# A change to a kernel

A Trainium2 kernel in raw Bass. Each change is traced through the code before it is run; then its result is given, and at the end why.

## The inputs

From the reference program:

~~~python
kernel_name = 'mk_decoder_postln_d1_seqx_r8_eb2bc0'
~~~

The reference program's inputs, by name, type and shape:

~~~text
x: float32 [2, 256, 512]
ctx_4096: float32 [2, 512, 512]
L0_attn_w_attn: float32 [512, 1536]
L0_attn_b_attn: float32 [1536]
L0_attn_w_proj: float32 [512, 512]
L0_attn_b_proj: float32 [512]
L0_xattn_Wq: float32 [512, 4096]
L0_xattn_Wk: float32 [512, 1024]
L0_xattn_Wv: float32 [512, 1024]
L0_xattn_Wo: float32 [4096, 512]
L0_xattn_q_norm_w: float32 [128]
L0_xattn_k_norm_w: float32 [128]
L0_ffn_up: float32 [16, 32, 128]
L0_ffn_down: float32 [16, 128, 32]
L0_ffn_perm: int32 [512]
~~~

## The kernel

This version passes the check below. Parts that the changes do not touch are left out, as marked.

~~~python
from contextlib import ExitStack
import concourse.bass as bass
from concourse import mybir
P = 128
ALU = mybir.AluOpType
ACT = mybir.ActivationFunctionType
AX = mybir.AxisListType
F32 = mybir.dt.float32
F32R = mybir.dt.float32r
I32 = mybir.dt.int32
B, S, D = 2, 256, 512
TOK = B * S
TT = TOK // P
KT = D // P
# ... lines 15 to 34 left out
def f32(ap):
    return ap.bitcast(F32)
# ... lines 37 to 168 left out
            order += [("QM", (1, 1)), ("WL", 2), ("WL", 3)]
        order.append(("XM", j))
        if j > 0:
            order.append(("XI", j - 1))
        order.append(("XE", j))
    parts(1)
    order.append(("XI", UT - 1))
    parts(max(0, ROWS * PARTS - q))
    parts(4)
    order += [("XS", UT), ("XS", UT + 1)]
    parts(1)
    assert q == ROWS * PARTS + 5
    return order
def self_attention_and_keys(nc, d, k):
    with ExitStack() as ctx:
        t = Tensors(nc, ctx)
        xT_hi, xT_lo = k.x1_hi, k.x1_lo
        w_raw = k.wq_raw
        w_hi = t.sb("w_hi", [P, 4, KT, D], F32R)
        w_lo = t.sb("w_lo", [P, 4, KT, D], F32R)
        qT, kT_even, kT_odd, bias, s_sb, pT, cT_hi, cT_lo = k.of_first_stage
        SLOT = (0, 1, 2, 3, 0, 1, 2)
        ON_VECTOR, ON_POOL = (0, 1, 2, 3, 4, 5, 6, 8), (7,)
        padded = [v[:].rearrange("p t (g e) -> p t g e", e=2 * SA_DIM) for v in (k.q_sq, k.q)]
        NCOLS = 3 * KT + 2
        col_rows = t.sb("col_rows", [NCOLS, P])
        cols = t.sb("cols", [P, NCOLS])
        nw = t.sb("nw", [P, 1])
        even = t.sb("even", [P, 1])
        odd = t.sb("odd", [P, 1])
        even_bias = t.sb("even_bias", [P, KT])
        minus_half = k.minus_half
        c_raw, rel = k.k_raw0[:, 0:D], k.k_raw0[:, D:D + S]
        proj_bias = pT[:, 0, 0:2, :].rearrange("p i t -> p (i t)")[:, 0:D]
        nm = t.sb("nm_self", [P, 2, QUAD, 2])
        rsum = t.sb("rsum_self", [P, 2, QUAD, 2])
        rinv = t.sb("rinv_self", [P, 2, QUAD, 2])
        stats = t.sb("stats1", [P, TT, 6])
        mv = t.sb("mv1", [P, TT, 2])
        var = t.sb("var1", [P, TT])
        rstd = t.sb("rstd1", [P, TT])
        k_rows = t.sb("k_rows", [P, KVH, HD])
        k_sq = t.sb("k_sq", [P, KVH // 2, HD])
        k_ss = t.sb("k_ss", [P, KVH])
        k_ms = t.sb("k_ms", [P, KVH])
        k_inv = t.sb("k_inv", [P, KVH])
        kT_st = t.sb("kT_st", [P, KVH, P])
        v_st = t.sb("v_st", [P, KVH, HD])
        x, bank, ident = k.x, k.bank, k.ident
        bias_in, proj_bias_in = t.sem("bias_in"), t.sem("proj_bias_in")
        x_in = [t.sem(f"x_in{j}") for j in range(TT)]
        w_in = [t.sem(f"w_in{i}") for i in range(KT)]
        const, mask, zeros = t.sem("const_ready"), t.sem("mask_ready"), t.sem("zeros_ready")
        xt_ps, xt_hi, xt_lo = t.sem("xt_ps"), t.sem("xt_hi"), t.sem("xt_lo")
        w_his, w_los, late_los = t.sem("w_his"), t.sem("w_los"), t.sem("late_los")
# ... lines 224 to 249 left out
        before = {4: ("K", 0), 7: ("K", 3), 5: ("K", 1), 6: ("K", 2)}
        place, quad, rows_over = {("CT", 0): (1, None)}, 0, {}
        ring_uses = 0
        for what, a in ORDER:
            if what == "S":
                quad = a
            if what == "XT" and quad < NQ - 1:
                place[what, a] = 0, ("E", quad)
                rows_over[quad + 1] = a
                continue
# ... lines 260 to 264 left out
            else:
                continue
# ... lines 267 to 273 left out
            return place[what, a][0]
        def tokens(j):
            return slice(j * P, (j + 1) * P)
        def half_keys(p):
            return slice(p * HALF, (p + 1) * HALF)
        def first_tile(j):
            g, tt = j // 2, j % 2
            return g, tt, slice(tt * GRP + g, tt * GRP + g + 1)
        def rows_of(n):
            b, j = (n % B, n // B) if n < B * CT else ((n - B * CT) // LT, CT + (n - B * CT) % LT)
            return b * KTL + j
        def split_of(p, i):
            if p < 7:
                return w_hi[:, SLOT[p], i, :], w_lo[:, SLOT[p], i, :]
            return k.wq_hi[:, i, :], k.wq_lo[:, i, :]
        @block.sync
        def _(sp):
            def load_weights(p):
                name, g = (("w_attn", 2), ("w_attn", 0), ("w_attn", 1), ("Wk", 0), ("Wk", 1), ("Wv", 0), ("Wv", 1),
                           ("w_proj", 0), ("Wq", 0), ("Wq", 1))[p]
# ... lines 294 to 299 stand in the diff
                        sp.wait_ge(late_los, KT * ON_POOL.index(p - 1) + i + 1)
                    sp.dma_start(w_raw[:, i, :], d[name][i * P:(i + 1) * P, g * D:(g + 1) * D]).then_inc(w_in[i], 16)
            def load_context(n):
                if n >= 1:
                    sp.wait_ge(ct_ps, n)
                sp.dma_start(c_raw, d["ctx"][n % 2, n // 2 * P:(n // 2 + 1) * P, :]).then_inc(c_in, 16)
            load_weights(0)
            sp.dma_start(col_rows[0:3 * KT, :], d["b_attn"].rearrange("(m p) -> m p", p=P)).then_inc(bias_in, 16)
            sp.dma_start(col_rows[3 * KT:3 * KT + 1, :], d["q_norm"].rearrange("(a n) -> a n", a=1)).then_inc(bias_in, 16)
            sp.dma_start(col_rows[3 * KT + 1:NCOLS, :], d["k_norm"].rearrange("(a n) -> a n", a=1)).then_inc(bias_in, 16)
            load_weights(1)
            sp.dma_start(proj_bias, d["b_proj"].rearrange("(a n) -> a n", a=1).to_broadcast([P, D])).then_inc(proj_bias_in, 16)
            load_context(0)
            load_weights(2)
            for p in range(3, 7):
                load_weights(p)
            load_context(1)
            v_view = k.v_dram.rearrange("h p (n e) -> p h n e", e=HD)
            k_view = k.kT_dram.rearrange("h p (n e) -> p h n e", e=P)
            for n in range(ROWS):
# ... lines 320 to 340 left out
        def _(pool):
            nc.gpsimd.memset(ident[:], 0.0).then_inc(const, 1)
# ... lines 343 to 345 left out
            nc.gpsimd.affine_select(out=ident[:], in_=ident[:], compare_op=ALU.not_equal, fill=1.0, base=0,
# ... lines 347 to 351 left out
            pool.wait_ge(const, 4)
            def late_lo(p, i):
                pool.wait_ge(w_his, KT * p + i + 1)
                hi, lo = split_of(p, i)
                nc.gpsimd.tensor_tensor(lo, w_raw[:, i, :], f32(hi), ALU.subtract).then_inc(late_los, 1)
            def alibi(c, i):
                b, m, odds = QUADS[c]
                h = PER_TILE * m + 2 * i + odds
                if c >= 1:
                    pool.wait_ge(s_half, QUAD * (c - 1) + i + 1)
                    pool.wait_ge(s_out, QUAD * (c - 1) + i + 1)
                nc.gpsimd.tensor_scalar(bias[:, i, :], rel, -SLOPES[h], 1.0, ALU.mult, ALU.mult).then_inc(bias_made, 1)
            def normalise(c, half):
                pool.wait_ge(rinv_made, 2 * c + half + 1)
                for i in (2 * half, 2 * half + 1):
                    nc.gpsimd.tensor_scalar(s_sb[:, c % 2, i, 0:P], s_sb[:, c % 2, i, 0:P], rinv[:, c % 2, i, 0:1], 1.0,
                                            ALU.mult, ALU.mult).then_inc(norm_made, 1)
                    nc.gpsimd.tensor_scalar(s_sb[:, c % 2, i, P:3 * P], s_sb[:, c % 2, i, P:3 * P],
                                            rinv[:, c % 2, i, 1:2], 1.0, ALU.mult, ALU.mult).then_inc(norm_made, 1)
# ... lines 371 to 377 stand in the diff
                if what == "WP":
# ... lines 379 to 388 stand in the diff
                        g = r // 2 - 1
                        w = slice(GH * g, GH * (g + 1))
                        pool.wait_ge(kms_made, 2 * n + g + 1)
                        nc.gpsimd.tensor_tensor(k_inv[:, w], k_ms[:, w], minus_half[:, w], ALU.pow).then_inc(kinv_made, 1)
                        pool.wait_ge(kinv_made, 2 * n + g + 1)
                        nc.gpsimd.tensor_tensor(k_rows[:, w, :], k_rows[:, w, :], k_inv[:, w].rearrange("p (h a) -> p h a", a=1)
                                                .to_broadcast([P, GH, HD]), ALU.mult).then_inc(knrm_made, 1)
                elif what == "QM" and a[1] == 0:
                    pool.wait_ge(k.first_ms, a[0] + 1)
                    w = slice(2 * GRP * a[0], 2 * GRP * (a[0] + 1))
                    nc.gpsimd.tensor_tensor(k.q_inv[:, w], k.q_ms[:, w], minus_half[:, w], ALU.pow).then_inc(k.first_inv, 1)
                elif what == "WL":
                    pool.wait_ge(w_his, KT * 9 + a + 1)
                    nc.gpsimd.tensor_tensor(k.wq_lo[:, a, :], w_raw[:, a, :], f32(k.wq_hi[:, a, :]), ALU.subtract)\
                        .then_inc(k.wq_split, 1)
                elif what == "XI":
                    pool.wait_ge(k.rinv_made, a + 1)
                    nc.gpsimd.tensor_scalar(k.prob[:, a, :], k.prob[:, a, :], k.rinv[:, a:a + 1], 1.0, ALU.mult, ALU.mult)\
                        .then_inc(k.prob_made, 1)
                elif what == "LN":
# ... lines 409 to 412 left out
        def _(act):
            def weights_hi(p, i):
                act.wait_ge(w_in[i], 16 * (p + 1))
                nc.scalar.activation(split_of(p, i)[0], w_raw[:, i, :], ACT.Copy).then_inc(w_his, 1)
            def context_hi(n):
                act.wait_ge(ct_ps, n + 1)
                nc.scalar.activation(cT_hi[:, n % 2, :, :], bank[:, bank_of("CT", n), :].rearrange("p (k t) -> p k t", k=KT),
                                     ACT.Copy).then_inc(ct_hi, 1)
# ... lines 421 to 427 left out
            def attention_hi(n):
                b, m, _ = QUADS[2 * n]
                act.wait_ge(o_ps, n + 1)
                nc.scalar.activation(xT_hi[:, m, b * S:(b + 1) * S], bank[:, bank_of("PV", n), 0:S], ACT.Identity,
                                     bias=cols[:, 2 * KT + m:2 * KT + m + 1]).then_inc(at_hi, 1)
            def keys_transposed(n, g):
# ... lines 434 to 436 left out
                nc.scalar.activation(kT_st[:, GH * g:GH * (g + 1), :].rearrange("p h e -> p (h e)"),
                                     bank[:, bank_of("KT", (n, g)), :], ACT.Copy, scale=nw[:]).then_inc(kt_out, 1)
            def part(n, r):
                if r == 0 and n >= 1:
                    act.wait_ge(g_ps, 4 * n)
                    if n >= 2:
                        act.wait_ge(v_store, 16 * (n - 1))
                    nc.scalar.activation(v_st[:, GH:KVH, :].rearrange("p h e -> p (h e)"),
                                         bank[:, bank_of("part", (n - 1, 6)), :], ACT.Copy).then_inc(vg_late, 1)
            def copy_keys(n, g):
                w = slice(GH * g, GH * (g + 1))
                act.wait_ge(g_ps, 4 * n + g + 1)
                if n >= 1:
                    act.wait_ge(kt_ps, 2 * n + g - 1)
                nc.scalar.activation(k_rows[:, w, :].rearrange("p h e -> p (h e)"),
                                     bank[:, bank_of("part", (n, 2 * g)), :], ACT.Copy).then_inc(kg_out, 1)
                act.wait_ge(kg_out, 2 * n + g + 1)
                if 2 * n + g >= 1:
                    act.wait_ge(kss_made, 2 * n + g)
                nc.scalar.activation(k_sq[:], k_rows[:, w, :], ACT.Square).then_inc(ksq_made, 1)
            def take_values_of(j):
                act.wait_ge(v_ps, j + 1)
                for odds in range(2):
                    lanes = slice(odds * SA_DIM, (odds + 1) * SA_DIM)
# ... lines 461 to 468 stand in the diff
            for i in range(KT):
                weights_hi(1, i)
            act.wait_ge(zeros, 2)
            for j in range(TT):
                take_values_of(j)
            act.wait_ge(col_ps, 1)
            nc.scalar.activation(cols[:], bank[:, 0, 0:NCOLS], ACT.Copy).then_inc(col_out, 1)
            act.wait_ge(col_out, 1)
            def queries_of(m):
                act.wait_ge(qk_ps, m + 1)
                nc.scalar.activation(qT[:, m, :], bank[:, 4 + m, :], ACT.Identity, bias=cols[:, m:m + 1])\
                    .then_inc(q_out, 1)
            def keys_of(m):
                act.wait_ge(qk_ps, KT + m + 1)
                nc.scalar.activation(kT_even[:, m, :], bank[:, 4 + m, :], ACT.Identity, bias=even_bias[:, m:m + 1],
                                     scale=even[:]).then_inc(k_out, 1)
            for i in range(KT):
                weights_hi(2, i)
            queries_of(0)
            queries_of(1)
            weights_hi(3, 0)
            weights_hi(3, 1)
            queries_of(2)
            weights_hi(3, 2)
            weights_hi(3, 3)
            weights_hi(4, 0)
            queries_of(3)
            context_hi(0)
            for i in range(1, KT):
                weights_hi(4, i)
            act.wait_ge(nw_made, 2)
            keys_of(0)
            weights_hi(5, 0)
            weights_hi(5, 1)
            keys_of(1)
            weights_hi(5, 2)
            weights_hi(5, 3)
            keys_of(2)
            keys_of(3)
            for what, a in ORDER:
# ... lines 509 to 514 left out
                elif what == "W":
                    if a == 8:
                        act.wait_ge(y_ps, TT)
                    for i in range(KT):
                        weights_hi(a, i)
                elif what == "WH6":
                    weights_hi(6, a)
                elif what == "WP":
                    weights_hi(7, a)
                elif what == "WH":
                    act.wait_ge(q_ps, TT)
                    weights_hi(9, a)
# ... lines 527 to 532 left out
                elif what == "XT":
                    act.wait_ge(x1t_ps, a + 1)
                    nc.scalar.activation(xT_hi[:, :, tokens(a)],
                                         bank[:, bank_of("XT", a), :].rearrange("p (k t) -> p k t", k=KT), ACT.Copy)\
                        .then_inc(x1t_hi, 1)
                elif what == "Q":
                    act.wait_ge(q_ps, a + 1)
                    nc.scalar.activation(k.q[:, a, :], bank[:, a, :], ACT.Copy).then_inc(q_rows_out, 1)
                elif what == "QT":
                    act.wait_ge(k.ring_full, a + 1)
                    nc.scalar.activation(k.qT_hi[:, :, tokens(a)],
                                         bank[:, bank_of("QT", a), :].rearrange("p (g t) -> p g t", g=GRP), ACT.Copy)\
                        .then_inc(k.qt_his, 1)
                elif what == "KS":
                    act.wait_ge(k.k_in[0], 16)
                    for p in range(2):
                        nc.scalar.activation(k.k_hi[:, 0, half_keys(p)], k.k_raw0[:, half_keys(p)], ACT.Copy)\
# ... lines 550 to 557 left out
        def _(dve):
# ... lines 559 to 565 left out
            def early_lo(p, i):
                dve.wait_ge(w_his, KT * p + i + 1)
                hi, lo = split_of(p, i)
                nc.vector.tensor_tensor(lo, w_raw[:, i, :], f32(hi), ALU.subtract).then_inc(w_los, 1)
            def context_lo(n):
                dve.wait_ge(ct_hi, n + 1)
                nc.vector.tensor_tensor(cT_lo[:, n % 2, :, :], bank[:, bank_of("CT", n), :].rearrange("p (k t) -> p k t", k=KT),
                                        f32(cT_hi[:, n % 2, :, :]), ALU.subtract).then_inc(ct_lo, 1)
# ... lines 574 to 582 left out
            def reciprocals(c, half):
                dve.wait_ge(p_made, 2 * QUAD * c + QUAD * (half + 1))
                w = slice(2 * half, 2 * half + 2)
# ... lines 586 to 591 left out
            def attention_lo(n):
                b, m, _ = QUADS[2 * n]
                w = slice(b * S, (b + 1) * S)
                dve.wait_ge(at_hi, n + 1)
                nc.vector.scalar_tensor_tensor(out=xT_lo[:, m, w], in0=bank[:, bank_of("PV", n), 0:S],
                                               scalar=cols[:, 2 * KT + m:2 * KT + m + 1], in1=f32(xT_hi[:, m, w]),
                                               op0=ALU.add, op1=ALU.subtract).then_inc(at_lo, 1)
            def take_values(n):
                dve.wait_ge(g_ps, 4 * n + 3)
                if n >= 1:
                    dve.wait_ge(v_store, 16 * n)
                nc.vector.tensor_copy(v_st[:, 0:GH, :].rearrange("p h e -> p (h e)"),
                                      bank[:, bank_of("part", (n, 4)), :]).then_inc(vg_out, 1)
            def part(n, r):
                if n == ROWS:
                    return
                if r in (3, 5):
                    g = r // 2 - 1
                    dve.wait_ge(ksq_made, 2 * n + g + 1)
                    nc.vector.tensor_reduce(k_ss[:, GH * g:GH * (g + 1)], k_sq[:], AX.X, ALU.add).then_inc(kss_made, 1)
                    w = slice(GH * g, GH * (g + 1))
                    dve.wait_ge(kss_made, 2 * n + g + 1)
# ... lines 614 to 621 stand in the diff
            for i in range(KT):
                early_lo(1, i)
            def odd_keys(m):
                dve.wait_ge(qk_ps, KT + m + 1)
                dve.wait_ge(k_out, m + 1)
                nc.vector.tensor_scalar(kT_odd[:, m, :], bank[:, 4 + m, :], cols[:, KT + m:KT + m + 1],
                                        odd[:], ALU.add, ALU.mult).then_inc(k_odd_out, 1)
            for i in range(KT):
                early_lo(2, i)
            dve.wait_ge(col_out, 1)
            nc.vector.tensor_tensor(nw[:], cols[:, 3 * KT:3 * KT + 1], cols[:, 3 * KT + 1:NCOLS], ALU.mult)\
                .then_inc(nw_made, 1)
            dve.wait_ge(mask, 7)
            nc.vector.tensor_scalar(even_bias[:], cols[:, KT:2 * KT], even[:], None, ALU.mult).then_inc(nw_made, 1)
            for i in range(KT):
                early_lo(3, i)
            early_lo(4, 0)
            context_lo(0)
            for i in range(1, KT):
                early_lo(4, i)
            odd_keys(0)
            early_lo(5, 0)
            early_lo(5, 1)
            odd_keys(1)
            early_lo(5, 2)
            early_lo(5, 3)
            odd_keys(2)
            odd_keys(3)
            for what, a in ORDER:
                if what == "W" and a in ON_VECTOR:
                    for i in range(KT):
                        early_lo(a, i)
                elif what == "WL6":
                    early_lo(6, a)
# ... lines 656 to 677 left out
                elif what == "XL":
                    dve.wait_ge(x1t_hi, a + 1)
                    nc.vector.tensor_tensor(xT_lo[:, :, tokens(a)],
                                            bank[:, bank_of("XT", a), :].rearrange("p (k t) -> p k t", k=KT),
                                            f32(xT_hi[:, :, tokens(a)]), ALU.subtract).then_inc(x1t_lo, 1)
                elif what == "X1":
                    dve.wait_ge(rstd_made, a + 1)
                    nc.vector.tensor_scalar(x[:, a, :], x[:, a, :], mv[:, a, 0:1], rstd[:, a:a + 1],
                                            ALU.subtract, ALU.mult).then_inc(x1_made, 1)
                elif what == "QT":
                    dve.wait_ge(k.qt_his, a + 1)
                    nc.vector.tensor_tensor(k.qT_lo[:, :, tokens(a)],
                                            bank[:, bank_of("QT", a), :].rearrange("p (g t) -> p g t", g=GRP),
                                            f32(k.qT_hi[:, :, tokens(a)]), ALU.subtract).then_inc(k.ring_out, 1)
                elif what == "QM":
                    half, step = a
                    w = slice(2 * GRP * half, 2 * GRP * (half + 1))
                    if step == 0:
                        dve.wait_ge(ss_part, 2 * GRP * (half + 1))
                        nc.vector.tensor_scalar(k.q_ms[:, w], k.q_ss[:, w], 1.0 / HD, RMS_EPS, ALU.mult, ALU.add)\
                            .then_inc(k.first_ms, 1)
                    else:
                        dve.wait_ge(k.first_inv, half + 1)
                        nc.vector.tensor_scalar(k.q_rms[:, w], k.q_inv[:, w], X_SCALE, None, ALU.mult).then_inc(k.first_rms, 1)
                        dve.wait_ge(k.first_rms, half + 1)
                elif what == "KS":
                    for p in range(2):
                        dve.wait_ge(k.first_hi, p + 1)
                        nc.vector.tensor_tensor(k.k_lo[:, 0, half_keys(p)], k.k_raw0[:, half_keys(p)],
                                                f32(k.k_hi[:, 0, half_keys(p)]), ALU.subtract).then_inc(k.k_split, 1)
# ... lines 708 to 717 left out
                elif what == "Q":
                    dve.wait_ge(q_rows_out, a + 1)
                    for g in range(GRP):
                        w = slice(g * HD, (g + 1) * HD)
# ... lines 722 to 726 left out
        def _(pe):
# ... lines 728 to 742 left out
                elif held == "XT":
                    pe.wait_ge(x1t_lo, i + 1)
                elif held == "QT":
                    pe.wait_ge(k.ring_out, i + 1)
                elif held == "Y":
                    pe.wait_ge(y_sum, i[0] + 1)
                elif i[1] < 4:
                    pe.wait_ge(kg_out, 2 * i[0] + i[1] // 2 + 1)
                elif i[1] == 4:
                    pe.wait_ge(vg_out, i[0] + 1)
                else:
                    pe.wait_ge(vg_late, i[0] + 1)
            def context_transposes(n):
                pe.wait_ge(c_in, 16 * (n + 1))
                if n > 0:
                    drained("CT", n)
                for i in range(KT):
                    last = nc.tensor.transpose(bank[:, bank_of("CT", n), tokens(i)], c_raw[:, tokens(i)], ident[:])
                last.then_inc(ct_ps, 1)
            def row_transposes(j):
# ... lines 763 to 771 stand in the diff
                if i == KT - 1:
# ... lines 773 to 780 stand in the diff
            row_transposes(3)
            for i, j in ((0, 2), (1, 2), (2, 0), (2, 1), (2, 2), (0, 3), (1, 3), (2, 3)):
                values(i, j)
            for j in range(TT):
                values(KT - 1, j)
            pe.wait_ge(bias_in, 48)
            nc.tensor.transpose(bank[:, 0, 0:NCOLS], col_rows[:], ident[0:NCOLS, 0:NCOLS]).then_inc(col_ps, 1)
            for m in range(2 * KT):
                if m == KT:
                    context_transposes(0)
                if m < KT:
                    pe.wait_ge(v_out, 2 * (m + 1))
                else:
                    pe.wait_ge(q_out, m - KT + 1)
                w = tokens(m % KT)
                for i in range(KT):
                    if m % KT == 0:
                        pe.wait_ge(w_los, KT + m + i + 1)
                    last = three_passes(nc, bank[:, 4 + m % KT, :], w_hi[:, 1 + m // KT, i, w], w_lo[:, 1 + m // KT, i, w],
                                        xT_hi[:, i, :], xT_lo[:, i, :], i == 0, i == KT - 1)
                last.then_inc(qk_ps, 1)
            def scores(c):
# ... lines 803 to 814 left out
                for qt in range(LT):
                    for i in range(QUAD):
                        r = slice(32 * i, 32 * (i + 1))
# ... lines 818 to 822 left out
            def transposes(c, i):
                pe.wait_ge(norm_made, 2 * (QUAD * c + i + 1))
                drained("T", (c, i))
                for j in range(3):
                    last = nc.tensor.transpose(bank[:, bank_of("T", (c, i)), tokens(j)], s_sb[:, c % 2, i, tokens(j)], ident[:])
# ... lines 828 to 841 left out
            def key_transposes(n, g):
                pe.wait_ge(knrm_made, 2 * n + g + 1)
                drained("KT", (n, g))
                for h in range(GH):
                    last = nc.tensor.transpose(bank[:, bank_of("KT", (n, g)), tokens(h)], k_rows[:, GH * g + h, :], ident[:])
                last.then_inc(kt_ps, 1)
            def part(n, r):
                if n == ROWS:
                    return
                if r % 2 == 0:
# ... lines 852 to 854 left out
                    elif n == 0:
                        pe.wait_ge(w_los, KT * (ON_VECTOR.index(3 + r // 2) + 1))
# ... lines 857 to 860 left out
                else:
                    if r == 0:
                        pe.wait_ge(x1t_lo, n - B * CT + 1)
                    w = tokens(n - B * CT)
                    rows_hi, rows_lo = xT_hi[:, :, w], xT_lo[:, :, w]
                slot = SLOT[3 + r // 2]
                for i in range(2 * (r % 2), 2 * (r % 2) + 2):
                    last = three_passes(nc, bank[:, bank_of("part", (n, r)), :], rows_hi[:, i, :], rows_lo[:, i, :],
                                        w_hi[:, slot, i, :], w_lo[:, slot, i, :], i == 0, i == KT - 1)
                if r % 2:
                    last.then_inc(g_ps, 1)
            for what, a in ORDER:
# ... lines 873 to 884 left out
                elif what == "Y":
                    j, half = a
                    if half == 0:
# ... lines 888 to 890 left out
                    for i in (2 * half, 2 * half + 1):
                        last = three_passes(nc, bank[:, bank_of("Y", j), :], xT_hi[:, i, tokens(j)], xT_lo[:, i, tokens(j)],
                                            k.wq_hi[:, i, :], k.wq_lo[:, i, :], i == 0, i == KT - 1)
                    if half:
                        last.then_inc(y_ps, 1)
                elif what == "XT":
                    pe.wait_ge(x1_made, a + 1)
                    drained("XT", a)
                    for i in range(KT):
                        last = nc.tensor.transpose(bank[:, bank_of("XT", a), tokens(i)], x[:, a, i * P:(i + 1) * P], ident[:])
                    last.then_inc(x1t_ps, 1)
                elif what == "Q":
                    pe.wait_ge(x1t_lo, a + 1)
                    if a == 0:
                        pe.wait_ge(s_out, QUAD * NQ)
                        pe.wait_ge(w_los, 8 * KT)
                    for i in range(KT):
                        last = three_passes(nc, bank[:, a, :], xT_hi[:, i, tokens(a)], xT_lo[:, i, tokens(a)],
                                            k.wq_hi[:, i, :], k.wq_lo[:, i, :], i == 0, i == KT - 1)
                    last.then_inc(q_ps, 1)
                elif what == "QT":
                    pe.wait_ge(q_rows_out, a + 1)
                    drained("QT", a)
                    for g in range(GRP):
                        last = nc.tensor.transpose(bank[:, bank_of("QT", a), tokens(g)], k.q[:, a, g * HD:(g + 1) * HD], ident[:])
                    last.then_inc(k.ring_full, 1)
                elif what == "XS":
# ... lines 918 to 924 left out
                    for a_hi, k_part, start, stop in ((k.qT_hi, k.k_hi, True, False), (k.qT_hi, k.k_lo, False, False),
                                                      (k.qT_lo, k.k_hi, False, True)):
                        for p in range(2):
                            last = nc.tensor.matmul(bank[:, 2 * (a % 2) + p, 0:HALF], a_hi[:, g, tokens(tt)],
# ... lines 929 to 956 left out
        self.use, self.bank = {}, {}
# ... lines 958 to 997 left out
def cross_attention(nc, d, k):
    with ExitStack() as ctx:
# ... lines 1000 to 1004 left out
        wo_hi = t.sb("wo_hi", [P, GRP, D], F32R)
        wo_lo = t.sb("wo_lo", [P, GRP, D], F32R)
# ... lines 1007 to 1011 left out
        wo_raw = t.sb("wo_raw", [P, GRP, D])
        x, bank, ident = k.x, k.bank, k.ident
# ... lines 1014 to 1051 left out
        def column(u, j):
            g, tt = tile_of(u, j)
            return slice(tt * GRP + g, tt * GRP + g + 1)
        def columns(b):
            return slice(2 * b * GRP, 2 * (b + 1) * GRP)
        @block.sync
        def _(sp):
            wq_view = d["Wq"].rearrange("(k p) (h n) -> h p k n", p=P, n=D)
# ... lines 1060 to 1102 left out
            sp.dma_start(perm_row_i, d["perm"].rearrange("(a n) -> a n", a=1).to_broadcast([P, D])).then_inc(perm_in, 16)
# ... lines 1104 to 1106 left out
        def _(pool):
# ... lines 1108 to 1114 left out
            def split(hi, lo, raw, count, done):
                nc.gpsimd.tensor_scalar(hi, raw, 1.0, 1.0, ALU.mult, ALU.mult).then_inc(piece_hi, 1)
                pool.wait_ge(piece_hi, count + 1)
                nc.gpsimd.tensor_tensor(lo, raw, f32(hi), ALU.subtract).then_inc(done, 1)
            def keys(b, piece, i, count):
                w = slice(piece * HALF, (piece + 1) * HALF)
                wait_alone(k_in[b], 16 * i + 16)
                split(k_hi[:, b, w], k_lo[:, b, w], k_raw[b][:, w], count, k_split)
            def values(b, piece, i, count):
                w = slice(piece * HALF, (piece + 1) * HALF)
                wait_alone(v_in[b], 16 * i + 16)
                split(v_hi[:, b, w], v_lo[:, b, w], v_raw[:, b, w], count, v_split)
# ... lines 1127 to 1140 left out
            def permutation():
                nc.gpsimd.iota(index_row, [[1, D]], base=0, channel_multiplier=0,
# ... lines 1143 to 1153 left out
            def body(turn):
# ... lines 1155 to 1158 left out
                if turn.first:
# ... lines 1160 to 1163 left out
                    values(1, 0, i, c)
                else:
                    norms(0, (0,))
                    wait_alone(o_full, UNITS * i)
                    values(1, 0, i, c)
                    norms(0, (1, 2, 3))
                values(1, 1, i, c + 1)
# ... lines 1171 to 1185 left out
                if turn.more:
                    wait_alone(o_full, UNITS * i + 2)
                    values(0, 0, i + 1, c + 8)
# ... lines 1189 to 1194 left out
                if turn.more:
                    inverse_rms(0, i + 1)
                    values(0, 1, i + 1, c + 9)
# ... lines 1198 to 1214 left out
        def _(act):
            def take_queries(tt, use, at):
                act.wait_ge(ring_full, use + 1)
                nc.scalar.activation(q[:, tt, :], bank[:, at, :], ACT.Copy).then_inc(q_out, 1)
            def split_queries(tt, use, at):
                act.wait_ge(ring_full, use + 1)
                nc.scalar.activation(qT_hi[:, :, tt * P:(tt + 1) * P], bank[:, at, :].rearrange("p (g t) -> p g t", g=GRP),
                                     ACT.Copy).then_inc(qt_his, 1)
# ... lines 1223 to 1229 left out
            for p in range(2):
                w = slice(p * HALF, (p + 1) * HALF)
                nc.scalar.activation(v_hi[:, 0, w], v_raw[:, 0, w], ACT.Copy).then_inc(first_values_hi, 1)
            def body(turn):
                i = turn.i
                for s in range(UNITS):
                    for what, a in turn.scalar_order(s):
                        if what == "E":
                            exponentials(TILES * i + UT * (s + 1) + a, (s + 1) % UNITS, a, 2 * (a % 2))
                        elif what == "T":
                            act.wait_ge(ring_full, turn.use[s, what, a] + 1)
                            nc.scalar.activation(pT_hi[:, a, :], bank[:, turn.bank[s, what, a], :], ACT.Copy)\
# ... lines 1242 to 1246 left out
                        elif what == "O":
                            act.wait_ge(o_full, UNITS * i + s + 1)
                            g, rows = 2 * (s % 2), slice(s // 2 * S, (s // 2 + 1) * S)
                            nc.scalar.activation(oT_hi[:, g:g + 2, rows], bank[:, 7, :].rearrange("p (g t) -> p g t", g=2),
                                                 ACT.Copy).then_inc(o_his, 1)
            turns(act, body)
            nc.scalar.activation(k.warm[:], ident[:, 0:1], ACT.Gelu).then_inc(k.warm_done, 1)
            for j in range(2):
                act.wait_ge(k.x2t_ps, j + 1)
                nc.scalar.activation(k.x1_hi[:, :, j * P:(j + 1) * P], bank[:, j, :].rearrange("p (k t) -> p k t", k=KT), ACT.Copy)\
                    .then_inc(k.x2t_hi, 1)
        @block.vector
        def _(dve):
            nc.vector.memset(flag[:], 0.0).then_inc(begun, 1)
            def sum_squares(tt, i, use, at):
                dve.wait_ge(q_out, TT * i + tt + 1 - TT)
                for g in range(GRP):
                    w = slice(g * HD, (g + 1) * HD)
# ... lines 1265 to 1278 left out
            def split_queries(tt, i, at):
                dve.wait_ge(qt_his, TT * i + tt + 1)
                w = slice(tt * P, (tt + 1) * P)
                nc.vector.tensor_tensor(qT_lo[:, :, w], bank[:, at, :].rearrange("p (g t) -> p g t", g=GRP),
                                        f32(qT_hi[:, :, w]), ALU.subtract).then_inc(ring_out, 1)
# ... lines 1284 to 1304 left out
            def normalise(i):
                dve.wait_ge(rstd_made, i + 1)
                nc.vector.tensor_scalar(x[:, i, :], x[:, i, :], k.mv[:, 0, i, 0:1], k.rstd[:, i:i + 1],
                                        ALU.subtract, ALU.mult).then_inc(x2_made, 1)
            def x2_lo(j):
                dve.wait_ge(k.x2t_hi, j + 1)
                w = slice(j * P, (j + 1) * P)
                nc.vector.tensor_tensor(k.x1_lo[:, :, w], bank[:, j, :].rearrange("p (k t) -> p k t", k=KT),
                                        f32(k.x1_hi[:, :, w]), ALU.subtract).then_inc(k.x2t_lo, 1)
            for p in range(2):
                w = slice(p * HALF, (p + 1) * HALF)
                dve.wait_ge(first_values_hi, p + 1)
                nc.vector.tensor_tensor(v_lo[:, 0, w], v_raw[:, 0, w], f32(v_hi[:, 0, w]), ALU.subtract).then_inc(v_split, 1)
            def body(turn):
                i = turn.i
                for s in range(UNITS):
                    u, n = (s + 1) % UNITS, TILES * i + UT * (s + 1)
                    for what, a in turn.vector_order(s):
# ... lines 1323 to 1326 left out
                        elif what == "T":
                            dve.wait_ge(pt_his, KTL * (UNITS * i + s) + a + 1)
                            nc.vector.tensor_tensor(pT_lo[:, a, :], bank[:, turn.bank[s, what, a], :],
                                                    f32(pT_hi[:, a, :]), ALU.subtract).then_inc(ring_out, 1)
# ... lines 1331 to 1336 left out
                        elif what == "O":
                            dve.wait_ge(o_his, UNITS * i + s + 1)
                            g, rows = 2 * (s % 2), slice(s // 2 * S, (s // 2 + 1) * S)
                            nc.vector.tensor_tensor(oT_lo[:, g:g + 2, rows],
                                                    bank[:, 7, :].rearrange("p (g t) -> p g t", g=2),
                                                    f32(oT_hi[:, g:g + 2, rows]), ALU.subtract).then_inc(o_out, 1)
# ... lines 1343 to 1346 left out
                if not turn.more:
# ... lines 1348 to 1351 left out
                    normalise(0)
# ... lines 1353 to 1355 left out
                    normalise(1)
# ... lines 1357 to 1359 left out
                    normalise(2)
# ... lines 1361 to 1363 left out
        def _(pe):
            def ring_free(use):
                pe.wait_ge(ring_out, use - RING + 1)
            def queries(tt, use, at):
                ring_free(use)
                for m in range(KT):
                    w = slice(tt * P, (tt + 1) * P)
# ... lines 1371 to 1373 left out
            def transposed_queries(tt, i, use, at, first=False):
# ... lines 1375 to 1378 left out
                for g in range(GRP):
                    last = nc.tensor.transpose(bank[:, at, g * P:(g + 1) * P], q[:, tt, g * HD:(g + 1) * HD], ident[:])
                last.then_inc(ring_full, 1)
            def scores(n, u, j, at):
                g, tt = tile_of(u, j)
                b, w = u // 2, slice(tt * P, (tt + 1) * P)
# ... lines 1385 to 1391 left out
            def output(tt, i, use, at, heads=range(GRP)):
                pe.wait_ge(o_out, UNITS * i + 2 * (tt // 2) + 2)
                w = slice(tt * P, (tt + 1) * P)
# ... lines 1395 to 1411 left out
            def x2_transposes(j):
                pe.wait_ge(x2_made, j + 1)
                pe.wait_ge(exp_made, TILES * KVH)
                for i in range(KT):
                    last = nc.tensor.transpose(bank[:, j, i * P:(i + 1) * P], x[:, j, i * P:(i + 1) * P], ident[:])
                last.then_inc(k.x2t_ps, 1)
            def body(turn):
                i = turn.i
                for s in range(UNITS):
                    u, b = (s + 1) % UNITS, s // 2
                    for what, a in turn.tensor_order(s):
                        use, at = turn.use.get((s, what, a)), turn.bank.get((s, what, a))
                        if what == "S":
                            if turn.first and s == 0 and a < 2:
                                continue
# ... lines 1427 to 1433 left out
                        elif what == "T":
                            if not (turn.first and use < RING):
                                ring_free(use)
                            for j in range(UT):
# ... lines 1438 to 1441 left out
                                last = nc.tensor.transpose(bank[:, at, j * P:(j + 1) * P],
                                                           prob[:, UT * (s % 2) + j, a * P:(a + 1) * P], ident[:])
                            last.then_inc(ring_full, 1)
                        elif what == "O":
# ... lines 1446 to 1450 left out
                            w = slice(a * HD, (a + 1) * HD)
# ... lines 1452 to 1481 left out
def feed_forward(nc, d, k, block):
    with ExitStack() as ctx:
# ... lines 1484 to 1487 left out
        up, up_hi, up_lo = by_head(wo_raw[:, 0, :]), by_head(k.k_hi[:, 0, 0:D]), by_head(k.k_lo[:, 0, 0:D])
        down = wo_raw[:, 1, :].rearrange("p (t q e) -> p t q e", q=HPT, e=FD)
        xT_hi, xT_lo = k.x1_hi, k.x1_lo
# ... lines 1491 to 1498 left out
        x, bank, ident, gather, scatter = k.x, k.bank, k.ident, k.gather, k.scatter
# ... lines 1500 to 1503 left out
        x2_made, xt_ps, xt_hi, xt_lo = k.x2_made, k.x2t_ps, k.x2t_hi, k.x2t_lo
# ... lines 1505 to 1514 left out
        last_z = bank[:, Z_BANK[TT - 1]:Z_BANK[TT - 1] + 2, 0:D // 2]
        HALF_D = D // 2
        X3_BANK = (3, 0)
        def columns(half):
            return slice(half * HALF_D, (half + 1) * HALF_D)
        def last_chunks(half):
            return slice(2 * half, 2 * half + 2), bank[:, X3_BANK[half], 0:2 * P].rearrange("p (k t) -> p k t", k=2)
        def tokens(j):
            return slice(j * P, (j + 1) * P)
# ... lines 1524 to 1526 left out
        def _(sp):
# ... lines 1528 to 1531 left out
            for i in range(TT):
# ... lines 1533 to 1536 left out
                sp.dma_start(d["out"].rearrange("b s d -> (b s) d")[tokens(i), :], x[:, i, :])\
# ... lines 1538 to 1540 left out
        def _(pool):
            def residual_lo(j):
                pool.wait_ge(res_his, j + 1)
                nc.gpsimd.tensor_tensor(res_lo[:, j, :], x[:, j, :], f32(res_hi[:, j, :]), ALU.subtract).then_inc(res_los, 1)
# ... lines 1545 to 1547 left out
            nc.gpsimd.tensor_tensor(up_lo, up, f32(up_hi), ALU.subtract).then_inc(up_los, 1)
# ... lines 1549 to 1560 left out
        def _(act):
            def permuted_hi(i):
                act.wait_ge(t_ps, i + 1)
                nc.scalar.activation(tT_hi[:, i, :], bank[:, 4 + i, :], ACT.Copy).then_inc(t_hi, 1)
# ... lines 1565 to 1569 left out
            def residual_hi(j):
                act.wait_ge(x2_made, j + 1)
                nc.scalar.activation(res_hi[:, j, :], x[:, j, :], ACT.Copy).then_inc(res_his, 1)
            nc.scalar.activation(ident_r, ident[:], ACT.Copy).then_inc(ident_out, 1)
            residual_hi(0)
            residual_hi(1)
            act.wait_ge(xt_ps, 3)
            nc.scalar.activation(xT_hi[:, :, tokens(2)], bank[:, 2, :].rearrange("p (k t) -> p k t", k=KT), ACT.Copy)\
                .then_inc(xt_hi, 1)
            residual_hi(2)
            for half in range(2):
                act.wait_ge(x3t_ps, half + 1)
                chunks, rows = last_chunks(half)
                nc.scalar.activation(xT_hi[:, chunks, tokens(3)], rows, ACT.Copy).then_inc(x3t_hi, 1)
# ... lines 1584 to 1589 left out
            nc.scalar.activation(yT_hi[:, KT - 1, :], bank[:, Y_BANK[KT - 1], :], ACT.Copy).then_inc(last_y_hi, 1)
# ... lines 1591 to 1595 left out
        def _(dve):
# ... lines 1597 to 1616 left out
            dve.wait_ge(xt_hi, 3)
            nc.vector.tensor_tensor(xT_lo[:, :, tokens(2)], bank[:, 2, :].rearrange("p (k t) -> p k t", k=KT),
                                    f32(xT_hi[:, :, tokens(2)]), ALU.subtract).then_inc(xt_lo, 1)
            dve.wait_ge(k.rstd_made, TT)
            nc.vector.tensor_scalar(x[:, TT - 1, :], x[:, TT - 1, :], k.mv[:, 0, TT - 1, 0:1], k.rstd[:, TT - 1:TT],
                                    ALU.subtract, ALU.mult).then_inc(x2_made, 1)
            for half in range(2):
                dve.wait_ge(x3t_hi, half + 1)
                chunks, rows = last_chunks(half)
                nc.vector.tensor_tensor(xT_lo[:, chunks, tokens(3)], rows, f32(xT_hi[:, chunks, tokens(3)]), ALU.subtract)\
                    .then_inc(x3t_lo, 1)
            def permuted_lo(i):
                dve.wait_ge(t_hi, i + 1)
                nc.vector.tensor_tensor(tT_lo[:, i, :], bank[:, 4 + i, :], f32(tT_hi[:, i, :]), ALU.subtract).then_inc(t_lo, 1)
            def result_split(i):
# ... lines 1632 to 1637 left out
                nc.vector.tensor_tensor(yT_lo[:, i, :], bank[:, Y_BANK[i], :], f32(yT_hi[:, i, :]), ALU.subtract)\
# ... lines 1639 to 1648 left out
            for half in range(2):
                dve.wait_ge(z_ps, TT + half)
                nc.vector.bn_stats(last_stats[:, half, :], last_z[:, half, :]).then_inc(y_stats, 1)
                if half == 0:
# ... lines 1653 to 1659 left out
            nc.vector.tensor_scalar(x[:, TT - 1, :].rearrange("p (a e) -> p a e", a=2), last_z, k.mv[:, 1, TT - 1, 0:1],
                                    k.rstd[:, 2 * TT - 1:2 * TT], ALU.subtract, ALU.mult).then_inc(last_ln_made, 1)
        @block.tensor
        def _(pe):
            def transposes(j):
                pe.wait_ge(x2_made, j + 1)
                if j == TT - 1:
                    pe.wait_ge(xt_lo, 2)
                for i in range(KT):
                    if j < TT - 1:
                        at = bank[:, j, tokens(i)]
                    else:
                        at = bank[:, X3_BANK[i // 2], tokens(i % 2)]
                    last = nc.tensor.transpose(at, x[:, j, i * P:(i + 1) * P], ident[:])
                    if j == TT - 1 and i % 2:
                        last.then_inc(x3t_ps, 1)
                if j < TT - 1:
                    last.then_inc(xt_ps, 1)
            def permute(i, b):
                w = slice(b * S, (b + 1) * S)
                for j in range(KT):
                    if b == B - 1 and i == 0 and j % 2 == 0:
                        pe.wait_ge(x3t_lo, j // 2 + 1)
                    nc.tensor.matmul(bank[:, 4 + i, w], gather[:, j, tokens(i)], xT_hi[:, j, w], start=j == 0, stop=False)
                    last = nc.tensor.matmul(bank[:, 4 + i, w], gather[:, j, tokens(i)], xT_lo[:, j, w], start=False,
# ... lines 1685 to 1687 left out
            def up_products(i):
# ... lines 1689 to 1695 left out
                for weights, rows, first, last in ((up_hi, tT_hi, True, False), (up_lo, tT_hi, False, False),
                                                   (up_hi, tT_lo, False, True)):
                    for r in range(HPT):
                        q = slice(FD * r, FD * (r + 1))
# ... lines 1700 to 1713 left out
            def scatter_group(i, j, half=None):
                pe.wait_ge(y_lo, i + 1)
                w = slice(j * P, (j + 1) * P)
                at, cols = (bank[:, Z_BANK[j], :], slice(0, D)) if half is None else (last_z[:, half, :], columns(half))
# ... lines 1718 to 1721 left out
            def residual(j, half=None):
                pe.wait_ge(ident_out, 1)
                pe.wait_ge(res_los, j + 1)
                at, cols = (bank[:, Z_BANK[j], :], slice(0, D)) if half is None else (last_z[:, half, :], columns(half))
# ... lines 1726 to 1732 left out
            pe.wait_ge(xt_lo, 2)
# ... lines 1734 to 1739 left out
            pe.wait_ge(xt_lo, TT - 1)
# ... lines 1741 to 1761 left out
            for half in range(2):
                residual(TT - 1, half)
                for i in range(KT):
                    scatter_group(i, TT - 1, half)
# ... lines 1766 to 1793 left out
def build(nc, d):
    with ExitStack() as ctx:
        t = Tensors(nc, ctx)
        k = Kept()
        k.x = t.sb("x_rows", [P, TT, D])
        k.x1_hi = t.sb("x1_hi", [P, KT, TOK], F32R)
        k.x1_lo = t.sb("x1_lo", [P, KT, TOK], F32R)
        k.wq_raw = t.sb("wq_raw", [P, KT, D])
        k.wq_hi = t.sb("wq_hi", [P, KT, D], F32R)
        k.wq_lo = t.sb("wq_lo", [P, KT, D], F32R)
        k.q = t.sb("q_rows", [P, TT, D])
        k.q_sq = t.sb("q_sq", [P, TT, D])
# ... lines 1806 to 1819 left out
        k.ident = t.sb("ident", [P, P])
        k.flag = t.sb("flag", [P, 1])
        k.warm, k.warm_done = t.sb("gelu_warm", [P, 1]), t.sem("gelu_warm_done")
        k.bank = ctx.enter_context(nc.psum_tensor("bank", [P, 8, 512], F32))
# ... lines 1824 to 1833 left out
_INS = {"x": "x", "ctx": "ctx_4096", "w_attn": "L0_attn_w_attn", "b_attn": "L0_attn_b_attn",
# ... lines 1835 to 1837 left out
def kernel(**inputs):
# ... lines 1839 to 1847 left out
    d["out"] = nc.dram_tensor("out", (B, S, D), F32, kind="ExternalOutput").ap()
    build(nc, d)
    return run_bass_kernel_spmd(nc, [arrays], core_ids=[0]).results[0]["out"]
~~~

## The check

Each version is built for the chip and then run in the instruction-level simulator with its race detector on. The run must end, and the outputs must be finite and agree with the reference within bounds. A version can fail by a data race, a semaphore race, a deadlock, NaN or inf, wrong values, a read of memory that it has not written, or a refusal by the build. The simulator fills memory that was never written with NaN and refuses most reads of bytes that still belong to an earlier tile.

## Change 1, to the kernel above

~~~diff
--- before.py
+++ after.py
@@ -294,6 +294,7 @@
                 for i in range(KT):
                     if p == 0:
                         sp.dma_start(x[:, i, :], d["x"].rearrange("b s d -> (b s) d")[tokens(i), :]).then_inc(x_in[i], 16)
+                        continue
                     elif p - 1 in ON_VECTOR:
                         sp.wait_ge(w_los, KT * ON_VECTOR.index(p - 1) + i + 1)
                     else:
@@ -371,7 +372,7 @@
             for i in range(QUAD):
                 alibi(0, i)
             pool.wait_ge(proj_bias_in, 16)
-            pool.wait_ge(xt_ps, TT)
+            pool.wait_ge(xt_ps, TT + 1)
             for j in range(TT):
                 nc.gpsimd.tensor_tensor(x[:, j, :], x[:, j, :], proj_bias, ALU.add).then_inc(xb_made, 1)
             for what, a in ORDER:
@@ -379,10 +380,14 @@
                     late_lo(7, a)
                 elif what == "R":
                     c, half = a
+                    keys_ahead = a == (7, 0)
+                    if keys_ahead:
+                        normalise(c, half)
                     if c + 1 < NQ:
                         alibi(c + 1, 2 * half)
                         alibi(c + 1, 2 * half + 1)
-                    normalise(c, half)
+                    if not keys_ahead:
+                        normalise(c, half)
                 elif what == "part":
                     n, r = a
                     if r in (3, 5) and n < ROWS:
@@ -461,8 +466,18 @@
                     nc.scalar.activation(padded[odds][:, j, :, lanes],
                                          bank[:, 4 + j, :].rearrange("p (g e) -> p g e", e=2 * SA_DIM)[:, :, lanes],
                                          ACT.Copy).then_inc(v_out, 1)
-            for j in range(TT):
-                act.wait_ge(xt_ps, j + 1)
+            for i in range(KT):
+                nc.scalar.dma_start(w_raw[:, i, :], d["w_attn"][i * P:(i + 1) * P, 2 * D:3 * D]).then_inc(w_in[i], 16)
+            def first_rows_hi(half):
+                act.wait_ge(xt_ps, half + 1)
+                chunks = slice(2 * half, 2 * half + 2)
+                nc.scalar.activation(xT_hi[:, chunks, tokens(0)], bank[:, 0, 2 * half * P:2 * (half + 1) * P]
+                                     .rearrange("p (k t) -> p k t", k=2), ACT.Copy).then_inc(xt_hi, 1)
+            first_rows_hi(0)
+            weights_hi(0, 0)
+            first_rows_hi(1)
+            for j in range(1, TT):
+                act.wait_ge(xt_ps, j + 2)
                 nc.scalar.activation(xT_hi[:, :, tokens(j)], bank[:, j, :].rearrange("p (k t) -> p k t", k=KT), ACT.Copy)\
                     .then_inc(xt_hi, 1)
                 weights_hi(0, j)
@@ -614,8 +629,17 @@
                     nc.vector.tensor_scalar(k_ms[:, w], k_ss[:, w], 1.0 / HD, RMS_EPS, ALU.mult, ALU.add).then_inc(kms_made, 1)
                 if r == 6:
                     take_values(n)
-            for j in range(TT):
-                dve.wait_ge(xt_hi, j + 1)
+            def first_rows_lo(half):
+                dve.wait_ge(xt_hi, half + 1)
+                chunks = slice(2 * half, 2 * half + 2)
+                nc.vector.tensor_tensor(xT_lo[:, chunks, tokens(0)], bank[:, 0, 2 * half * P:2 * (half + 1) * P]
+                                        .rearrange("p (k t) -> p k t", k=2), f32(xT_hi[:, chunks, tokens(0)]), ALU.subtract)\
+                    .then_inc(xt_lo, 1)
+            first_rows_lo(0)
+            early_lo(0, 0)
+            first_rows_lo(1)
+            for j in range(1, TT):
+                dve.wait_ge(xt_hi, j + 2)
                 nc.vector.tensor_tensor(xT_lo[:, :, tokens(j)], bank[:, j, :].rearrange("p (k t) -> p k t", k=KT),
                                         f32(xT_hi[:, :, tokens(j)]), ALU.subtract).then_inc(xt_lo, 1)
                 early_lo(0, j)
@@ -763,9 +787,20 @@
                 pe.wait_ge(x_in[j], 16)
                 for i in range(KT):
                     last = nc.tensor.transpose(bank[:, j, tokens(i)], x[:, j, i * P:(i + 1) * P], ident[:])
+                    if j == 0 and i == 1:
+                        last.then_inc(xt_ps, 1)
                 last.then_inc(xt_ps, 1)
+            def first_values():
+                pe.wait_ge(xt_hi, 1)
+                pe.wait_ge(w_his, 1)
+                nc.tensor.matmul(bank[:, 4, :], xT_hi[:, 0, tokens(0)], w_hi[:, 0, 0, :], start=True, stop=False)
+                pe.wait_ge(xt_lo, 1)
+                nc.tensor.matmul(bank[:, 4, :], xT_lo[:, 0, tokens(0)], w_hi[:, 0, 0, :], start=False, stop=False)
+                row_transposes(1)
+                pe.wait_ge(w_los, 1)
+                nc.tensor.matmul(bank[:, 4, :], xT_hi[:, 0, tokens(0)], w_lo[:, 0, 0, :], start=False, stop=False)
             def values(i, j):
-                pe.wait_ge(xt_lo, j + 1)
+                pe.wait_ge(xt_lo, j + 2 if j > 0 or i > 1 else 1)
                 pe.wait_ge(w_los, i + 1)
                 last = three_passes(nc, bank[:, 4 + j, :], xT_hi[:, i, tokens(j)], xT_lo[:, i, tokens(j)],
                                     w_hi[:, 0, i, :], w_lo[:, 0, i, :], i == 0, i == KT - 1)
@@ -773,8 +808,7 @@
                     last.then_inc(v_ps, 1)
             pe.wait_ge(const, 4)
             row_transposes(0)
-            row_transposes(1)
-            values(0, 0)
+            first_values()
             row_transposes(2)
             for i, j in ((0, 1), (1, 0), (1, 1)):
                 values(i, j)
~~~

### Trace

1. The hunks in order.
   - Sync: for `p == 0`, `continue` after the `x` load, so the first `w_raw` loads leave that queue.
   - Pool: `xt_ps` threshold goes from `TT` to `TT + 1`.
   - Pool: `R` with `a == (7, 0)` runs `normalise` before the two `alibi` calls.
   - ACT: four `nc.scalar.dma_start` into `w_raw` with `w_in[i]`; tile 0 of the rows is taken in two halves from bank 0, and later tiles wait `j + 2`.
   - DVE: the same halving for `xT_lo`, bank 0, `xt_lo`.
   - PE: an extra `xt_ps` increment after the second transpose of tile 0; `first_values` on bank 4; new `xt_lo` thresholds in `values`; a new issue order.

2. Weight loads. Does the moved DMA race the next one on `w_raw`? ACT issues `w_attn[i*P:(i+1)*P, 2*D:3*D]`, which is the `("w_attn", 2)` of `p = 0`, into `w_raw[:, i, :]` and adds 16 to `w_in[i]`. The sync queue, at `p = 1`, waits `w_los >= KT * 0 + i + 1`. That count comes from `early_lo(0, i)`, which waited `w_his >= i + 1`, which waited `w_in[i] >= 16`. So the first load has landed and both of its readers are done before the second load starts. The 16 and 32 thresholds on `w_in[i]` cannot be met by mixed increments. The Trainium skill's DMA page has DMAs from ACT go through HWDGE, so the issuer is legal. The loads close.

3. Counts of `xt_ps`. PE adds 1 after i = 1 of tile 0, 1 after i = 3, then 1 each for tiles 1, 2 and 3: values 1, 2, 3, 4, 5. ACT waits 1 and 2 for the halves, then `j + 2` = 3, 4, 5. Pool waits 5 before adding `proj_bias` in place to `x`, so every transpose has read its rows. These thresholds agree.

4. Counts of `xt_hi` and `xt_lo`. ACT adds 1, 2 for the halves, then 3, 4, 5. DVE waits 1, 2, then 3, 4, 5, and its `xt_lo` runs the same way. `values(1, 0)` waits `xt_lo >= 1`; it reads chunk 1 of tile 0, which lies in chunks 0:2, so one half suffices. `values(2, 0)` waits 2, for chunks 2:4. `values(0, 1)` waits 3, `values(0, 3)` waits 5. No chunk is read before it is written.

5. `first_values` on bank 4. The first matmul has `start=True` and waits `xt_hi >= 1` and `w_his >= 1`; the second waits `xt_lo >= 1`; the third waits `w_los >= 1`. `row_transposes(1)` stands between, writing bank 1, so it does not clear the bits of bank 4. `values(1, 0)` follows with `i == 0` false, and the last comes at i = 3. The group keeps a single opening matmul. Can it hang? ACT needs `xt_ps` 2 for the second half, which PE issued in `row_transposes(0)` before any of these waits; DVE then needs `xt_hi` 1 and `w_his` 1. `xt_ps` 3 comes from `row_transposes(1)`, issued before the `w_los` wait. No cycle.

6. Bank 0 during the first half. PE writes `bank[:, 0, tokens(i)]` for i = 0..3. After i = 1 it increments `xt_ps` to 1, then goes on to issue i = 2 and i = 3 into columns 256..511 of the same bank, over all 128 partitions. ACT's `first_rows_hi(0)` waits only `act.wait_ge(xt_ps, 1)` and then reads `bank[:, 0, 0:256]`. Does anything keep PE's i = 2 and i = 3 away from that read? PE has no wait between transposes i = 1 and i = 3: `row_transposes` waits once on `x_in[j]` at the top. ACT has no wait for the value 2 before the first read. The two accesses touch disjoint columns but the same 2 KiB bank (512 fp32) in the same four quadrants. The Trainium skill's PSUM page says two engines on one bank and quadrant at once collide even at disjoint columns, and that the hardware neither arbitrates nor stalls. So the write and the read are unordered on one bank. This does not close.

7. Bank 0 between ACT and DVE. DVE's `first_rows_lo(0)` starts at `xt_hi >= 1` and reads columns 0:256. ACT meanwhile runs `weights_hi(0, 0)` and then `first_rows_hi(1)`, which waits `xt_ps >= 2` and reads columns 256:512 of bank 0. ACT has no wait on `xt_lo`, so this read and DVE's read are also unordered on one bank. The same page counts read against read as a collision. `weights_hi(0, 0)` only delays ACT; it orders nothing against DVE. Before the change a single ACT read followed all four transposes, and DVE's read followed that one. The later code in `feed_forward` puts its two halves in separate banks, `X3_BANK = (3, 0)`; tile 0 here has no such separation.

8. The Pool reorder. At c = 7, half 0, `normalise` waits `rinv_made >= 15` before `alibi(8, 0)` and `alibi(8, 1)`. Could quad 8's bias be needed by DVE ahead of that reciprocal? The order list around the two events is among the lines left out, so a hang cannot be shown here. Data order is kept: both bodies keep their own waits, and `normalise` touches `s_sb` while `alibi` touches `bias`. It is reached much later than the start of the kernel.

9. Weighing. Semaphore counts, DMA handover and the accumulation group all hold. The fault met first is in tile 0: transposes i = 2, 3 write bank 0 while ACT, released at `xt_ps` 1, may read it, with the ACT and DVE reads of step 7 as a second instance. The Pool reorder is only an open question and comes later. The forecast is a PSUM bank conflict reported by the race detector.

Verdict before the run: it fails with a data race (chance of passing: 8 in 100).

### Result

The version failed with a data race.

~~~text
PsumBankConflict: PSUM bank conflict (core 0): Activation READ(bank) and the earlier PE WRITE(bank) both use PSUM bank 0, partitions 0-31, and nothing orders them: the earlier instruction is PE instruction #4 and engine Activation is only synchronized with PE instructions through #2.
Prior Instruction I-2242 :  PE Matmult out=[dt.float32@bank_set+384:[[4096, 128], [1, 128]]] in=[dt.float32@ident_set:[[128, 128], [1, 128]], dt.float32@x_rows_set+384:[[2048, 128], [1, 128]]] start_tensor_calc=True stop_tensor_calc=True is_transpose=True tile_size=(128, 128) tile_position=(0, 0)  update:S[xt_ps]++1
Current Instruction I-716 : ACT Activation wait:S[xt_ps]>=1 out=[dt.float32r@x1_hi_set:[[2048, 128], [512, 2], [1, 128]]] in=[dt.float32@bank_set:[[4096, 128], [1, 256]], 0, 1, 0] func=ActivationFunctionType.Copy  update:S[xt_hi]++1
~~~

## Trying a fix

Step 6 found it: the ACT read released at `xt_ps` 1 is ordered only through PE #2, while PE #4 (`bank_set+384`, i = 3) writes bank 0. Step 7 names its twin. Giving half 1 its own bank cures both; bank 3 is free until `row_transposes(3)`.

~~~diff
--- before.py
+++ after.py
@@ -472,5 +472,5 @@
                 act.wait_ge(xt_ps, half + 1)
                 chunks = slice(2 * half, 2 * half + 2)
-                nc.scalar.activation(xT_hi[:, chunks, tokens(0)], bank[:, 0, 2 * half * P:2 * (half + 1) * P]
+                nc.scalar.activation(xT_hi[:, chunks, tokens(0)], bank[:, 3 * half, 2 * half * P:2 * (half + 1) * P]
                                      .rearrange("p (k t) -> p k t", k=2), ACT.Copy).then_inc(xt_hi, 1)
             first_rows_hi(0)
@@ -633,5 +633,5 @@
                 dve.wait_ge(xt_hi, half + 1)
                 chunks = slice(2 * half, 2 * half + 2)
-                nc.vector.tensor_tensor(xT_lo[:, chunks, tokens(0)], bank[:, 0, 2 * half * P:2 * (half + 1) * P]
+                nc.vector.tensor_tensor(xT_lo[:, chunks, tokens(0)], bank[:, 3 * half, 2 * half * P:2 * (half + 1) * P]
                                         .rearrange("p (k t) -> p k t", k=2), f32(xT_hi[:, chunks, tokens(0)]), ALU.subtract)\
                     .then_inc(xt_lo, 1)
@@ -787,5 +787,6 @@
                 pe.wait_ge(x_in[j], 16)
                 for i in range(KT):
-                    last = nc.tensor.transpose(bank[:, j, tokens(i)], x[:, j, i * P:(i + 1) * P], ident[:])
+                    at = 3 if j == 0 and i > 1 else j
+                    last = nc.tensor.transpose(bank[:, at, tokens(i)], x[:, j, i * P:(i + 1) * P], ident[:])
                     if j == 0 and i == 1:
                         last.then_inc(xt_ps, 1)
~~~

Half 0 stays in bank 0 and half 1 goes to bank 3, so neither PE's later writes nor ACT's second read meets a half-0 reader. Reuse of bank 3 by `row_transposes(3)` follows `values(0, 1)`, whose `xt_lo >= 3` covers both readers of half 1. All counts stay. The remaining risk is the Pool reorder at `(7, 0)`, whose order list is left out, and unseen users of these semaphores. Chance of passing: 83 in 100.

The patched version passed the check.

The run confirms that the split halves, the counts and the reuse of bank 3 pass the check; the patched version was not run on a chip. The patch cures the fault: the halves lie in different banks, with no wait added, and it gives up no part of the change. Bank 5 would also serve, since `values(0, 1)`, its first printed writer, waits `xt_lo >= 3`. The run tested the Pool reorder only with the rest.

## Why change 1 failed

The rule that decides is by bank and quadrant, as the Trainium skill's PSUM page has it: disjoint columns do not separate two engines. Before the change tile 0 raised `xt_ps` once, after its fourth transpose, and DVE's read waited for ACT's, so one chain of waits ordered all three users of bank 0.

A chip would be harmed if the accesses overlapped in time: that page measures `PSUM_COLLISION` for a TensorE write beside a ScalarE read at disjoint columns, mostly with wrong data for the reader. How often this kernel would overlap on a chip is not run.

The trace in hindsight. The forecast before the first run was right. Step 6 decided it. Step 7's second pair, DVE's read of the first half beside ACT's read of the second, follows from the printed waits. The message does not name it, so it stays not run, and the patched version has it no longer, since the halves lie in banks 0 and 3. The counts of steps 3 to 5 recount correctly. Step 8 rested on the left-out order list; the patched version keeps that Pool reorder, so under the check it did no harm.

To carry over. When a change signals part of a PSUM tile early, so that a reader starts while TensorE still writes, check whether the remaining writes fall in the same 2 KiB bank and quadrants with no wait that orders them against the read. The same question holds for any two engines on one bank and quadrant, two readers included.
